# A change to a kernel

A Trainium2 kernel in raw Bass. Each change is traced through the code before it is run; then its result is given, and at the end why.

## The inputs

From the reference program:

~~~python
kernel_name = 'mk_seq_postln_d1_jaxref_r8_39df27'
_drawn_inputs = setup_inputs
def setup_inputs(seed: int=0):
    np.random.seed(seed)
    _w = jnp.asarray
    def _L0_attn_setup():
        import jax, jax.numpy as jnp
        import numpy as np
        D_MODEL = 128
        NUM_HEADS = 16
        D_K = D_MODEL // NUM_HEADS
        ROPE_THETA = 10000.0
        def _apply_rope(t):
            S, dk = (t.shape[-2], t.shape[-1])
            inv_freq = 1.0 / ROPE_THETA ** (jnp.arange(0, dk, 2) / dk)
            angles = jnp.outer(jnp.arange(S), inv_freq)
            cos = jnp.repeat(jnp.cos(angles), 2, axis=-1).astype(t.dtype)
            sin = jnp.repeat(jnp.sin(angles), 2, axis=-1).astype(t.dtype)
            t_even = t[..., 0::2]
            t_odd = t[..., 1::2]
            t_rot = jnp.stack([-t_odd, t_even], axis=-1).reshape(t.shape)
            return t * cos + t_rot * sin
        key = jax.random.key(seed)
        kx, kq, kk, kv, ko = jax.random.split(key, 5)
        B, S = (4, 256)
        std = (2.0 / (D_MODEL + D_MODEL)) ** 0.5
        def w(k):
            return jax.random.truncated_normal(k, -3.0, 3.0, (D_MODEL, D_MODEL), jnp.float32) * std
        return {'x': jax.random.normal(kx, (B, S, D_MODEL), jnp.float32), 'Wq': w(kq), 'Wk': w(kk), 'Wv': w(kv), 'Wo': w(ko)}
    _L0_attn_in = _L0_attn_setup()
    def _L0_ffn_setup():
        import jax, jax.numpy as jnp
        import numpy as np
        B, S, H, E, F = (2, 256, 128, 8, 512)
        key = jax.random.key(seed)
        k1, k2, k3, k4 = jax.random.split(key, 4)
        h = jax.random.normal(k1, (B, S, H), dtype=jnp.float32)
        Wr = jax.random.normal(k2, (H, E), dtype=jnp.float32) / np.sqrt(H)
        W1 = jax.random.normal(k3, (E, H, F), dtype=jnp.float32) / np.sqrt(H)
        W2 = jax.random.normal(k4, (E, F, H), dtype=jnp.float32) / np.sqrt(F)
        return {'h': h, 'Wr': Wr, 'W1': W1, 'W2': W2}
    _L0_ffn_in = _L0_ffn_setup()
    _d = {'L0_attn_x': _L0_attn_in['x'], 'L0_attn_Wq': _L0_attn_in['Wq'], 'L0_attn_Wk': _L0_attn_in['Wk'], 'L0_attn_Wv': _L0_attn_in['Wv'], 'L0_attn_Wo': _L0_attn_in['Wo'], 'L0_ffn_Wr': _L0_ffn_in['Wr'], 'L0_ffn_W1': _L0_ffn_in['W1'], 'L0_ffn_W2': _L0_ffn_in['W2']}
    _x0 = _d['L0_attn_x']
    _d['L0_attn_x'] = jax.random.normal(jax.random.fold_in(jax.random.key(seed), 1), (4, 1024, 128), dtype=_x0.dtype)
    del _x0
    return _d
def setup_inputs(seed=0):
    import zlib
    import numpy as np
    out = dict(_drawn_inputs(seed))
    spreads = {}
    factors = {}
    for name, (base, spread) in spreads.items():
        noise = np.random.default_rng([zlib.crc32(name.encode()), seed]).standard_normal(out[name].shape)
        drawn = base * np.exp(spread * noise) if base else spread * noise
        out[name] = jnp.asarray(drawn.astype(out[name].dtype))
    for name, factor in factors.items():
        out[name] = (out[name] * factor).astype(out[name].dtype)
    return out
~~~

## The kernel

This version passes the check below. Parts that the changes do not touch are left out, as marked.

~~~python
from contextlib import ExitStack
import numpy as np
import concourse.bass as bass
from concourse import mybir
F32 = mybir.dt.float32
BF16 = mybir.dt.bfloat16
U32 = mybir.dt.uint32
ALU = mybir.AluOpType
ACT = mybir.ActivationFunctionType
AX = mybir.AxisListType
P = 128
D = 128
H = 16
DK = D // H
G = 4
NG = H // G
NEG = -3.0e38
EPS = 1e-5
SHIFT_AT = 96
SLOTS = 3
RING = 4
def score_items():
    out = []
    for half in range(2):
        for j in range(4 * half + 4):
            w = 512 - max(0, P * j - 512 * half)
            out += [(half, j, (0, 1, 2, 3))] if w <= 256 else [(half, j, (0, 1)), (half, j, (2, 3))]
    return out
def max_items():
    out = []
    for i in range(8):
        if i < 2:
            out.append((0, i, (0, 1, 2, 3)))
        elif i < 4:
            out += [(0, i, (0, 1)), (0, i, (2, 3))]
        else:
            out += [(1, i, (h,)) for h in range(G)]
    return out
E_ITEMS = score_items()
M_ITEMS = max_items()
NE, NM = len(E_ITEMS), len(M_ITEMS)
M_HALF = sum(1 for m in M_ITEMS if m[0] == 0)
E_HALF = sum(1 for e in E_ITEMS if e[0] == 0)
DIAGONAL = [j >= 4 * half for half, j, _ in E_ITEMS]
PV_GROUPS = sorted({(half, j) for half, j, _ in E_ITEMS})
PV_LAST = [max(n for n, e in enumerate(E_ITEMS) if e[:2] == g) for g in PV_GROUPS]
GROUP_OF = [PV_GROUPS.index(e[:2]) for e in E_ITEMS]
PV_PARTS = [1 if j == 0 else GROUP_OF.count(n) for n, (_, j) in enumerate(PV_GROUPS)]
NPV = len(PV_GROUPS)
IN_SLOT = ("E", "M", "MT", "N", "P", "AT", "O", "XT", "LG", "CT", "D")
LEAD = 7
M_FIXED = 120
LN_STEPS, CHOICE_STEPS, RANK_STEPS = 6, 24, 16
def maxima_of(db, g):
    items = [("M", db, g, m) for m in range(NM)]
    return items[:M_HALF + 3] + [("MT", db, g, 0)] + items[M_HALF + 3:]
def frame(db, g, maxima, extra, start=0, stop=NE, late=0):
    e_work = [0 if e < start + late else (512 - max(0, P * j - 512 * half)) * len(heads)
              for e, (half, j, heads) in enumerate(E_ITEMS[:stop])]
    m_work = [P * (M_ITEMS[m][1] + 1) * len(M_ITEMS[m][2]) + M_FIXED if kind == "M" else M_FIXED
              for kind, _, _, m in maxima]
    steps, n = [], 0
    for e in range(start, stop):
        share = sum(e_work[start:e + 1]) / sum(e_work[start:])
        while n < len(maxima) and sum(m_work[:n + 1]) <= share * sum(m_work) + 1:
            steps.append(maxima[n])
            n += 1
        steps.append(("E", db, g, e))
        steps += extra.get(e, [])
    return steps
def output_steps(db, g, first):
    before = {} if first else {2: [("C", *unit_before(db, g), 1)], 4: [("N", *unit_before(db, g), 1)]}
    if (db, g) == (1, 1):
        before[NE - 1] = [("MT", 1, 2, 1)]
    if not first and (db, g) != (0, 2):
        before[1] = [("MT", db, g, 1)]
    return {8: [("C", db, g, 0)], 10: [("N", db, g, 0)], **before}
def unit_before(db, g):
    return (db, g - 1) if g else (db - 1, NG - 1)
def merge(*plans):
    out = {}
    for plan in plans:
        for e, steps in plan.items():
            out[e] = out.get(e, []) + steps
    return out
def projection_plan():
    p = lambda *ms: [("P", 1, 0, m) for m in ms]
    split = lambda which, i: [("G", 1, which, i)]
    return {0: p(0), 1: p(1), 2: p(2), 4: split(0, 0), 5: p(3) + split(0, 1), 6: split(0, 2), 7: p(4) + split(0, 3),
            8: split(0, 4) + [("SQ", 1, 0, 0)], 9: split(1, 0), 10: split(1, 1), 11: split(1, 2) + p(5),
            12: split(1, 3), 13: split(1, 4) + [("SQ", 1, 0, 1), ("SK", 1, 0, 0)]}
def ending(db):
    one = lambda kind, m=0: (kind, db, 0, m)
    ln = [one("L", i) for i in range(LN_STEPS)]
    choice = [one("R", i) for i in range(CHOICE_STEPS)]
    rank = [one("K", i) for i in range(RANK_STEPS)]
    scatter = [one("S", t) for t in range(8)]
    frame0 = {5: [one("AT")], 7: [one("O")], 8: ln[0:3], 11: ln[3:5], 13: ln[5:6], 15: [one("XT")], 16: [one("LG")],
              17: choice[0:6], 18: choice[6:12], 19: choice[12:18]}
    frame1 = merge({0: choice[18:24], 2: [one("CT")], 17: [one("F")]},
                   {3 + i: rank[4 * i:4 * i + 4] for i in range(4)}, {7 + t: [scatter[t]] for t in range(8)})
    return frame0, frame1
def laid(*units):
    return [("V", 1, g, 0) for g in units]
def numbered(steps):
    out, n = [], 0
    steps = steps + [("D", 0, 0, i) for i in range(-sum(x[0] in IN_SLOT for x in steps) % SLOTS)]
    for step in steps:
        out.append((*step, n))
        n += step[0] in IN_SLOT
    return out, n
def units_2_3(last):
    if last:
        weights = {5: [("W2", 0, 0, 0)]}
        return frame(0, 2, maxima_of(0, 3), merge(output_steps(0, 2, False), weights)) + frame(0, 3, [], output_steps(0, 3, False))
    return (frame(0, 2, maxima_of(0, 3), merge(output_steps(0, 2, False), projection_plan()))
            + frame(0, 3, maxima_of(1, 0), merge(output_steps(0, 3, False), {
                0: [("SK", 1, 1, 0)], 6: laid(0), 7: laid(1), 8: laid(2), 10: [("SK", 1, 2, 0)]}), late=3))
def units_0_1():
    end0, end1 = ending(0)
    own = {6: [("SK", 1, 3, 0)], 8: laid(3)}
    return (frame(1, 0, maxima_of(1, 1), merge(output_steps(1, 0, False), end0, own))
            + frame(1, 1, maxima_of(1, 2), merge(output_steps(1, 1, False), end1)))
def steps_before():
    steps = [("P", 1, 0, m) for m in range(3)] + [("G", 1, 0, i) for i in range(5)] + [("SQ", 1, 0, 0)]
    steps += [("P", 1, 0, 3), ("P", 1, 0, 4)] + [("G", 1, 1, i) for i in range(5)] + [("SQ", 1, 0, 1)]
    steps += [("SK", 1, g, 0) for g in range(NG)] + [("P", 1, 0, 5)] + laid(*range(NG))
    first, second = maxima_of(1, 0), maxima_of(1, 1)
    extra = output_steps(1, 0, True)
    steps += first[:M_HALF + LEAD]
    steps += frame(1, 0, first[M_HALF + LEAD:], extra, stop=E_HALF)
    steps += second[:3] + [("MT", 1, 0, 1)] + second[3:LEAD]
    steps += frame(1, 0, second[LEAD:], extra, start=E_HALF)
    steps += frame(1, 1, maxima_of(1, 2), output_steps(1, 1, False))
    return numbered(steps)
def steps_of_batch(last):
    if not last:
        return numbered([("X", 1, 0, 0)] + units_2_3(False) + units_0_1())
    one = lambda kind, m=0: (kind, 0, 0, m)
    end = [("C", 0, NG - 1, 1), ("N", 0, NG - 1, 1), one("AT"), one("O")] + [one("L", i) for i in range(LN_STEPS)]
    end += [one("XT"), one("LG")] + [one("R", i) for i in range(CHOICE_STEPS)] + [one("CT")]
    end += [one("K", i) for i in range(RANK_STEPS)] + [one("S", t) for t in range(8)]
    return numbered(units_2_3(True) + end)
def build(nc, x, Wq, Wk, Wv, Wo, Wr, W1, W2, cos, sin, out):
    B, S, _ = x.shape
    E, _, F = W1.shape
    NT = S // P
    FC = F // P
    T = B * NT
    NTILES = 2 * T + E
    REGION = (T + 1) * P
    RT, RT_CNT = CHOICE_STEPS + RANK_STEPS, 17
    DW = D + 2
    SCALE = float(DK) ** -0.5
    assert S == 1024 and D == P and F == 512 and E == 8
    before, n_before = steps_before()
    body, n_body = steps_of_batch(False)
    tail, _ = steps_of_batch(True)
    assert n_before % SLOTS == 0 and n_body % SLOTS == 0
    ctx = ExitStack()
    with ctx:
        def sb(name, shape, dt=F32):
            return ctx.enter_context(nc.sbuf_tensor(name, shape, dt))
        def sem(name):
            return ctx.enter_context(nc.semaphore(name))
        slot = [ctx.enter_context(nc.psum_tensor(f"slot{i}", [P, 2, 512], F32)) for i in range(SLOTS)]
        opsum = [ctx.enter_context(nc.psum_tensor(f"opsum{i}", [P, 512], F32)) for i in range(2)]
        ident = sb("ident", [P, P])
        identb = sb("identb", [P, P], BF16)
        maskb = sb("maskb", [P, P], BF16)
        before_b = sb("before_b", [P, P], BF16)
        onesb = sb("onesb", [P, P], BF16)
        neg_half = sb("neg_half", [P, NT])
        blank = sb("blank", [P, NTILES - 2 * T + E, DW])
        counts = sb("counts", [P, NTILES], mybir.dt.int32)
# ... lines 176 to 185 left out
        x_rows = nc.dram_tensor("x_rows", ((E + 1) * REGION, DW), F32).ap()
        y_rows = nc.dram_tensor("y_rows", ((NTILES + E) * P, D), F32).ap()
        w2s = sb("w2s", [P, E, FC, D])
        attention = ctx.enter_context(ExitStack())
        def sb(name, shape, dt=F32):
            return attention.enter_context(nc.sbuf_tensor(name, shape, dt))
# ... lines 192 to 196 left out
        wide_rope = sb("wide_rope", [P, NT * DW])
# ... lines 198 to 227 left out
        q_dram = nc.dram_tensor("q_dram", (B, H, 3, DK, S), BF16).ap()
        k_dram = nc.dram_tensor("k_dram", (B, H, 5, DK, S), BF16).ap()
# ... lines 230 to 239 left out
        vaug_done = sem("vaug_done")
        split_chain = sem("split_chain")
        parts_out = sem("parts_out")
        stack_in = [sem(f"stack_in{g}") for g in range(NG)]
        mparts_done = sem("mparts_done")
# ... lines 245 to 260 left out
        x1_kept = sem("x1_kept")
        x1_free = sem("x1_free")
        run_zero = sem("run_zero")
        x1_done = sem("x1_done")
# ... lines 265 to 275 left out
        N_TABLE = 17 + E
        N_CONSTS = 16 + 2 * NG
        phase = ctx.enter_context(ExitStack())
        block = phase.enter_context(nc.Block())
        def sections(eng, do):
            do(-1, before)
            with eng.Fori(0, B - 1) as b:
                do(b, body)
            do(B - 1, tail)
        def slot_of(b, n):
            if isinstance(b, int) and b < 0:
                return n % SLOTS, n // SLOTS
            return n % SLOTS, n_before // SLOTS + n // SLOTS + b * (n_body // SLOTS)
        def taken(eng, b, steps, kind, db, g, m):
            n = next(x[4] for x in steps if x[:4] == (kind, db, g, m))
            s, used = slot_of(b, n)
            eng.wait_ge(left[s], used + 1)
        def place(heads, h, w):
            return h % 2, (h // 2) * w if len(heads) == G else 0
        def width(half, j):
            return 512 - max(0, P * j - 512 * half)
        def tokens(b):
            return slice(NT * b, NT * b + NT) if isinstance(b, int) else bass.ds(b * NT, NT)
        def bc(s_):
            return s_.unsqueeze(2).to_broadcast([P, s_.shape[1], D])
        def norm_squares(pool, k, y, sq):
            pool.wait_ge(dve_chain, 4 * k + 3)
            nc.gpsimd.tensor_tensor(sq, y, y, ALU.mult).then_inc(ln_sq, 1)
        def norm_power(pool, k):
            pool.wait_ge(ln_var, k + 1)
            nc.gpsimd.tensor_tensor(stat[:, 3, :], stat[:, 0, :], neg_half[:, :], ALU.pow).then_inc(ln_pow, 1)
# ... lines 307 to 324 left out
        def split_step(eng, ops, bb, which, m):
            if m:
                eng.wait_ge(split_chain, 5 * (2 * bb + which) + m)
            if m == 0:
                ops.tensor_tensor(rope, tcos[:, :], tsin[:, :], ALU.add).then_inc(split_chain, 1)
            elif m == 2:
                ops.tensor_tensor(rest[:, :], rope, parts[:, which, 0, :], ALU.subtract).then_inc(split_chain, 1)
            else:
                ops.tensor_tensor(parts[:, which, 2, :], rest[:, :], parts[:, which, 1, :], ALU.subtract
                                  ).then_inc(split_chain, 1)
        @block.sync
        def _(sp):
# ... lines 337 to 343 left out
            def store_parts(bb, which):
                sp.wait_ge(split_chain, 5 * (2 * bb + which + 1))
                dram = (q_dram, k_dram)[which]
                for at in range(dram.shape[2]):
                    sp.dma_start(dram[bb, :, at], parts[:, which, at % 3, :]).then_inc(parts_out, 16)
            def load_stack(bb, g):
                sp.wait_ge(parts_out, 128 * bb + 128)
                heads = slice(G * g, G * g + G)
                for r in range(3):
                    rows = slice(3 * DK * r, 3 * DK * (r + 1))
                    q_src = q_dram[bb, heads].rearrange("h n d s -> (n d) h s")
                    for half in range(2):
                        sp.dma_start(stq[g][rows, half, :, :],
                                     q_src[:, :, 512 * half:512 * half + 512]).then_inc(stack_in[g], 16)
                    sp.dma_start(stk[g][rows, :, :],
                                 k_dram[bb, heads, r:r + 3].rearrange("h n d s -> (n d) h s")).then_inc(stack_in[g], 16)
            def shift_rows(u, g, half):
                sp.wait_ge(mparts_done, 2 * u + half + 1)
                for part in range(3):
                    sp.dma_start(stq[g][SHIFT_AT + part:SHIFT_AT + part + 1, half, :, :],
                                 mparts[:, half, part, :]).then_inc(mrow_in[half], 16)
# ... lines 365 to 368 left out
            def section(b, steps):
                for kind, db, g, m, n in steps:
                    if kind == "SQ":
                        store_parts(b + db, m)
                    if kind == "SK":
                        if steps is before:
                            sp.wait_ge(zeroed[g], 2)
                        else:
                            sp.wait_ge(pv_done, 1 + NPV * (NG * b + g + 1))
                        load_stack(b + db, g)
                    if kind == "MT":
                        shift_rows(NG * (b + db) + g, g, m)
                    if kind == "W2":
                        sp.wait_ge(pv_done, 1 + NPV * (NG * b + 2))
                        sp.dma_start(w2s[:, :, :, :], W2.rearrange("e (c p) h -> p e c h", p=P)).then_inc(w2_in, 16)
# ... lines 384 to 389 left out
        def _(pe):
# ... lines 391 to 393 left out
            def pv_group(b, steps, db, g, n, part):
# ... lines 395 to 398 left out
                if part == 0:
                    taken(pe, b, steps, "E", db, g, PV_LAST[n])
                if first == 0 and DIAGONAL[PV_LAST[n]]:
                    pe.wait_ge(masked, sum(DIAGONAL) * u + sum(DIAGONAL[:PV_LAST[n] + 1]))
# ... lines 403 to 414 left out
            def fill(b, steps, kind, db, g, m, n):
                s, used = slot_of(b, n)
                ps = slot[s]
                if not (steps is before and n < SLOTS):
                    pe.wait_ge(left[s], used)
                at = lambda t: ps[:, t // 4, P * (t % 4):P * (t % 4) + P]
                if kind == "P" and m == 0:
                    for t in range(NT):
                        src = xall[:, t, :] if steps is before else xnext[:, t, :]
                        if steps is not before and t == 0:
                            pe.wait_ge(xnext_done, b + 1)
                        mm = nc.tensor.transpose(at(t), src, ident[:, :])
                elif kind == "P":
                    if m == 1:
                        taken(pe, b, steps, "P", 1, 0, 0)
                        pe.wait_ge(w_in, 96)
                        pe.wait_ge(wrot, 4)
# ... lines 432 to 440 left out
                elif kind == "M":
                    half, i, heads = M_ITEMS[m]
                    if m == 0:
                        pe.wait_ge(stack_in[g], 16 * 9 * (b + db + 1))
                        if steps is before and g == 0:
                            pe.wait_ge(consts, N_CONSTS)
                    keys = P * (i + 1)
                    for h in heads:
                        for c in range(0, keys, 512):
# ... lines 450 to 452 left out
                            mm = nc.tensor.matmul(ps[:, bank, col:col + w], stq[g][0:SHIFT_AT, half, h, P * (i % 4):P * (i % 4) + P],
                                                  stk[g][0:SHIFT_AT, h, c:c + w], start=True, stop=not diag,
                                                  skip_group_check=True)
                            if diag:
                                mm = nc.tensor.matmul(ps[:, bank, col + w - P:col + w], identb[:, :], maskb[:, :],
                                                      start=False, stop=True, skip_group_check=True)
                elif kind == "MT":
                    taken(pe, b, steps, "M", db, g, NM - 1 if m else M_HALF - 1)
                    mm = nc.tensor.transpose(ps[0:16, 0, 0:P], negm[:, g % 2, m, :], ident[:, :])
                elif kind == "E":
# ... lines 463 to 475 left out
                elif kind == "AT":
                    taken(pe, b, steps, "N", 0, NG - 1, 1)
                    for t in range(NT):
                        mm = nc.tensor.transpose(at(t), attn[:, t, :], ident[:, :])
# ... lines 480 to 483 left out
                elif kind == "LG":
                    taken(pe, b, steps, "XT", 0, 0, 0)
                    pe.wait_ge(wr_in, 16)
                    for t in range(NT):
# ... lines 488 to 495 left out
                elif kind == "O":
                    taken(pe, b, steps, "AT", 0, 0, 0)
                    for t in range(NT):
                        mm = nc.tensor.matmul(at(t), attnT[:, P * t:P * t + P], wo[:, :], start=True, stop=True,
                                              skip_group_check=True)
                if kind == "D":
                    pe.sem_inc(filled[s], 1)
                else:
                    mm.then_inc(filled[s], 1)
            def section(b, steps):
                waiting = []
                for kind, db, g, m, n in steps:
                    if kind == "C":
                        while waiting and waiting[0] < (db, g, NPV if m else 4):
                            pv_group(b, steps, *waiting.pop(0))
                    if kind not in IN_SLOT:
                        continue
                    if kind == "E":
                        while waiting:
                            wdb, wg, group, part = waiting[0]
                            item = PV_LAST[group]
                            late = part == 1 or DIAGONAL[item] and PV_PARTS[group] == 1
                            if NE * (NG * (db - wdb) + g - wg) + m - item < 2 + late:
                                break
                            pv_group(b, steps, *waiting.pop(0))
                    fill(b, steps, kind, db, g, m, n)
                    if kind == "E":
                        if m in PV_LAST:
                            group = PV_LAST.index(m)
                            waiting += [(db, g, group, part) for part in range(PV_PARTS[group])]
                for group in waiting:
                    pv_group(b, steps, *group)
            sections(pe, section)
        @block.scalar
        def _(act):
            act.sem_inc(osb_done, 2)
            def section(b, steps):
                for kind, db, g, m, n in steps:
                    s, used = slot_of(b, n)
                    flat = slot[s][:, :, :].rearrange("p a c -> p (a c)")
                    if kind == "P" and m == 0:
                        act.wait_ge(filled[s], used + 1)
                        nc.scalar.activation(xT[:, :], flat, ACT.Copy).then_inc(left[s], 1)
                    if kind == "P" and m == 5:
                        act.wait_ge(filled[s], used + 1)
                        if steps is not before:
                            act.wait_ge(vaug_done, NG * (b + 1))
                        nc.scalar.activation(vraw[:, :, :].rearrange("p a c -> p (a c)"), flat,
                                             ACT.Copy).then_inc(left[s], 1)
                    if kind == "E":
                        half, j, heads = E_ITEMS[m]
                        if not (steps is before and g == 0 and m < RING):
                            e = m - RING
                            act.wait_ge(pv_done, 2 + NPV * (NG * (b + db) + g + e // NE) + GROUP_OF[e % NE])
                        act.wait_ge(filled[s], used + 1)
                        wide = width(half, j) * len(heads) // 2
                        nc.scalar.activation(probs[m % RING][:, :, 0:wide], slot[s][:, :, 0:wide], ACT.Exp,
                                             scale=SCALE).then_inc(left[s], 1)
                    if kind == "C":
                        act.wait_ge(pv_done, 1 + NPV * (NG * (b + db) + g) + (NPV if m else 4))
                        nc.scalar.activation(osb[:, m, :], opsum[m][:, :], ACT.Copy).then_inc(osb_done, 1)
                    if kind == "G" and m in (1, 3):
                        act.wait_ge(split_chain, 5 * (2 * (b + db) + g) + m)
                        nc.scalar.activation(parts[:, g, m // 2, :], rope if m == 1 else rest[:, :],
                                             ACT.Copy).then_inc(split_chain, 1)
                    if kind == "R" and m == 2:
                        act.wait_ge(rt_chain, RT * b + 2)
                        nc.scalar.activation(rt[1][:, :, :], rt[0][:, :, :], ACT.Exp).then_inc(rt_exp, 1)
                    if kind == "XT":
                        act.wait_ge(x1_done, b + 1)
                        nc.scalar.activation(x1[1][:, :, 0:D], x1[0][:, :, 0:D], ACT.Copy).then_inc(x1_twin, 1)
                    if kind in ("AT", "XT"):
                        act.wait_ge(filled[s], used + 1)
                        nc.scalar.activation(attnT[:, :], flat, ACT.Copy).then_inc(left[s], 1)
            sections(act, section)
        @block.vector
        def _(dve):
            two_ones = float(np.array([0x3F803F80], np.uint32).view(np.float32)[0])
            keys = [stk[g].rearrange("p h k -> p (h k)").bitcast(F32) for g in range(NG)]
            def stack_keys(g):
                nc.vector.memset(keys[g], 0.0).then_inc(keys_zeroed, 1)
                dve.wait_ge(keys_zeroed, g + 1)
                nc.vector.memset(keys[g][SHIFT_AT:SHIFT_AT + 3, :], two_ones).then_inc(zeroed[g], 1)
            stack_keys(0)
            dve.wait_ge(w_in, 96)
            for w, r in ((wq, wqr), (wk, wkr)):
                pair = w[:, :].rearrange("p (c two) -> p c two", two=2)
                rot = r[:, :].rearrange("p (c two) -> p c two", two=2)
                nc.vector.tensor_scalar(rot[:, :, 0], pair[:, :, 1], -1.0, None, ALU.mult).then_inc(wrot, 1)
                nc.vector.tensor_copy(rot[:, :, 1], pair[:, :, 0]).then_inc(wrot, 1)
            def section(b, steps):
                for kind, db, g, m, n in steps:
                    s, used = slot_of(b, n)
                    ps = slot[s]
                    flat = ps[:, :, :].rearrange("p a c -> p (a c)")
                    if kind == "P" and 1 <= m < 5:
                        dve.wait_ge(filled[s], used + 1)
                        if m in (1, 3) and not (steps is before and m == 1):
                            which = (m - 3) // 2
                            dve.wait_ge(split_chain, 5 * (2 * (b + db) + which) + 1)
                        if m % 2:
                            nc.vector.tensor_tensor(tcos[:, :], flat, cosT[:, :], ALU.mult).then_inc(left[s], 1)
                        else:
                            nc.vector.tensor_tensor(tsin[:, :], flat, sinT[:, :], ALU.mult).then_inc(left[s], 1)
                    if kind == "SQ" and steps is before and m == 1:
                        for unit in range(1, NG):
                            stack_keys(unit)
                    if kind == "G" and m % 2 == 0 and steps is before:
                        if m == 0:
                            taken(dve, b, steps, "P", 1, 0, 2 * g + 1)
                            taken(dve, b, steps, "P", 1, 0, 2 * g + 2)
                        split_step(dve, nc.vector, b + db, g, m)
                    if kind == "M":
                        half, i, heads = M_ITEMS[m]
                        dve.wait_ge(filled[s], used + 1)
                        keys = P * (i + 1)
                        out_ = negm[:, g % 2, half, :].rearrange("p (j a q) -> p a j q", a=2, j=2)
                        q = i % 4
                        if len(heads) == G:
                            src = ps[:, :, 0:2 * keys].rearrange("p a (j k) -> p a j k", j=2)
                            dst = out_[:, :, :, q]
                        elif len(heads) == 2:
                            src = ps[:, :, 0:keys]
                            dst = out_[:, :, heads[0] // 2, q]
                        else:
                            src = flat[:, 0:keys]
                            dst = out_[:, heads[0] % 2, heads[0] // 2, q:q + 1]
                        nc.vector.tensor_reduce(dst, src, AX.X, ALU.max, negate=True).then_inc(left[s], 1)
                    if kind == "MT":
                        dve.wait_ge(filled[s], used + 1)
                        if not (steps is before and g == 0):
                            dve.wait_ge(mparts_done, 2 * (NG * (b + db) + g - 1) + m + 1)
                        nc.vector.tensor_copy(mrow[:, m, :], ps[0:16, 0, 0:P]).then_inc(left[s], 1)
                    if kind == "N":
                        u = NG * (b + db) + g
                        dve.wait_ge(filled[s], used + 1)
                        view = ps[:, 0, :].rearrange("p (t h c) -> p t h c", t=4, h=G)
                        nc.vector.reciprocal(rsum[:, m, :, :], view[:, :, :, DK]).then_inc(dve_recip, 1)
                        dve.wait_ge(dve_recip, 2 * u + m + 1)
                        nc.vector.tensor_tensor(
                            attn[:, 4 * m:4 * m + 4, G * DK * g:G * DK * (g + 1)].rearrange("p t (h c) -> p t h c", h=G),
                            view[:, :, :, 0:DK], rsum[:, m, :, :].unsqueeze(3).to_broadcast([P, 4, G, DK]),
                            ALU.mult).then_inc(left[s], 1)
                    if kind == "O":
                        dve.wait_ge(filled[s], used + 1)
                        nc.vector.tensor_tensor(res, ps[:, :, :].rearrange("p a (c d) -> p (a c) d", d=D),
                                                xall[:, tokens(b), :], ALU.add).then_inc(left[s], 1)
                    if kind == "L":
                        if m == 0:
                            taken(dve, b, steps, "O", 0, 0, 0)
                        layer_norm(dve, b, res, sq, m)
                        if m == LN_STEPS - 1:
                            dve.wait_ge(x1_free, b + 1)
                            nc.vector.tensor_tensor(x1[0][:, :, 0:D], res, bc(stat[:, 3, :]), ALU.mult).then_inc(x1_done, 1)
                    if kind == "LG":
                        dve.wait_ge(filled[s], used + 1)
                        nc.vector.tensor_copy(rt[0][:, :, :].rearrange("p t e -> p (t e)"), ps[:, 0, 0:NT * E]
                                              ).then_inc(left[s], 1)
                    if kind == "R":
                        if m == 0:
                            taken(dve, b, steps, "LG", 0, 0, 0)
                        choose(b, m)
                        if m == 0:
                            dve.wait_ge(x1_done, b + 1)
                            settled()
                            nc.vector.tensor_copy(xall[:, tokens(b), :], x1[0][:, :, 0:D]).then_inc(x1_kept, 1)
                    if kind == "CT":
                        dve.wait_ge(filled[s], used + 1)
                        nc.vector.tensor_copy(before_it[:, :, :, :].rearrange("p w t e -> p (w t e)"),
                                              ps[:, 0, 0:2 * NT * E]).then_inc(left[s], 1)
                    if kind == "K":
                        if m == 0:
                            taken(dve, b, steps, "CT", 0, 0, 0)
                        rank(b, m)
                    if kind == "X":
                        dve.wait_ge(x_rest_in, 16)
                        dve.wait_ge(vaug_done, NG * (b + 1))
                        settled()
                        nc.vector.tensor_copy(xnext[:, :, :], xall[:, tokens(b + 1), :]).then_inc(xnext_done, 1)
                    if kind == "D":
                        dve.wait_ge(filled[s], used + 1)
                        dve.sem_inc(left[s], 1)
            def settled():
                dve.sem_inc(dve_settled, 1)
            def over_experts(s_):
                return s_.unsqueeze(2).to_broadcast([P, s_.shape[1], E])
            def over_tiles(s_):
                return s_.unsqueeze(1).to_broadcast([P, NT, E])
# ... lines 684 to 749 left out
                def step(ins):
                    done[0] += 1
                    ins.then_inc(table_done, 1)
                    dve.wait_ge(table_done, done[0])
# ... lines 754 to 790 left out
        def _(pool):
            pool.sem_inc(x1_free, 1)
            nc.gpsimd.memset(ident[:, :], 0.0).then_inc(ident_done, 1)
            pool.wait_ge(ident_done, 1)
            nc.gpsimd.affine_select(out=ident[:, :], in_=ident[:, :], compare_op=ALU.not_equal, fill=1.0, base=0,
                                    pattern=[[-1, P]], channel_multiplier=1).then_inc(ident_done, 1)
            for g in range(NG):
                nc.gpsimd.memset(stq[g][:, :, :, :].rearrange("p a h q -> p (a h q)").bitcast(F32), 0.0
                                 ).then_inc(zeroed[g], 1)
            nc.gpsimd.memset(maskb[:, :], 0.0).then_inc(consts, 1)
            pool.wait_ge(consts, 1)
            nc.gpsimd.affine_select(out=maskb[:, :], in_=maskb[:, :], compare_op=ALU.is_ge, fill=NEG, base=0,
                                    pattern=[[-1, P]], channel_multiplier=1).then_inc(consts, 1)
            pool.wait_ge(ident_done, 2)
            nc.gpsimd.tensor_copy(identb[:, :], ident[:, :]).then_inc(consts, 1)
            nc.gpsimd.memset(neg_half[:, :], -0.5).then_inc(consts, 1)
            nc.gpsimd.memset(blank[:, :, :], 0.0).then_inc(consts, 1)
            nc.gpsimd.memset(onesb[:, :], 1.0).then_inc(consts, 1)
            nc.gpsimd.memset(before_b[:, :], 1.0).then_inc(consts, 1)
            nc.gpsimd.iota(counts[:, :], [[1, NTILES]], base=0, channel_multiplier=0).then_inc(consts, 1)
            nc.gpsimd.iota(y_row[:, :, :], [[T * P, 2], [P, NT]], base=0, channel_multiplier=1).then_inc(consts, 1)
            pool.wait_ge(consts, 9)
            nc.gpsimd.iota(blank[:, :, D].bitcast(U32), [[P, NTILES - 2 * T + E]], base=2 * T * P,
                           channel_multiplier=1).then_inc(consts, 1)
            nc.gpsimd.affine_select(out=before_b[:, :], in_=before_b[:, :], compare_op=ALU.is_gt, fill=0.0, base=0,
                                    pattern=[[1, P]], channel_multiplier=-1).then_inc(consts, 1)
            nc.gpsimd.tensor_copy(tile_no[:, :], counts[:, :]).then_inc(consts, 1)
            nc.gpsimd.tensor_copy(y_of[:, :, :], y_row[:, :, :]).then_inc(consts, 1)
            pool.wait_ge(consts, 13)
            nc.gpsimd.tensor_scalar(first_rows[:, :], tile_no[:, 0:E], float(REGION), 0.0, ALU.mult, ALU.add
                                    ).then_inc(consts, 1)
            nc.gpsimd.tensor_scalar(rev[:, :], tile_no[:, 0:E], -1.0, float(E), ALU.mult, ALU.add
                                    ).then_inc(consts, 1)
            nc.gpsimd.memset(tinfo[:, :, :], 0).then_inc(consts, 1)
            for g in range(NG):
                nc.gpsimd.memset(vaug[g][:, :, :, :], 0.0).then_inc(consts, 1)
            pool.wait_ge(consts, 16 + NG)
            for g in range(NG):
                nc.gpsimd.memset(vaug[g][:, :, :, DK:DK + 1], 1.0).then_inc(consts, 1)
            pool.wait_ge(consts, N_CONSTS)
            def settled():
                pool.sem_inc(pool_settled, 1)
            def lay_v(g):
                settled()
                nc.gpsimd.tensor_copy(vaug[g][:, :, :, 0:DK],
                                      vraw[:, :, G * DK * g:G * DK * (g + 1)].rearrange("p t (h c) -> p t h c", h=G)
                                      ).then_inc(vaug_done, 1)
            def split_max(u, first, m):
                if not first:
                    pool.wait_ge(mrow_in[m], 48 * u)
                k = 3 * (2 * u + m)
                a, r, p = mrow[:, m, :], mrest[:, m, :], mparts[:, m]
                settled()
                nc.gpsimd.tensor_copy(p[:, 0, :], a).then_inc(max_chain, 1)
                pool.wait_ge(max_chain, k + 1)
                nc.gpsimd.tensor_tensor(r, a, p[:, 0, :], ALU.subtract).then_inc(max_chain, 1)
                nc.gpsimd.tensor_tensor(p[:, 1, :], a, p[:, 0, :], ALU.subtract).then_inc(max_chain, 1)
                pool.wait_ge(max_chain, k + 3)
                nc.gpsimd.tensor_tensor(p[:, 2, :], r, p[:, 1, :], ALU.subtract).then_inc(mparts_done, 1)
            def section(b, steps):
                for kind, db, g, m, n in steps:
                    if kind == "G" and m % 2 == 0 and steps is not before:
                        if m == 0:
                            taken(pool, b, steps, "P", 1, 0, 2 * g + 2)
                            pool.wait_ge(parts_out, 128 * (b + db))
                        split_step(pool, nc.gpsimd, b + db, g, m)
                    if kind == "V":
                        if (steps is before or steps is body) and g == 0:
                            taken(pool, b, steps, "P", 1, 0, 5)
                        if steps is not before:
                            pool.wait_ge(pv_done, 1 + NPV * (NG * b + g + 1))
                        lay_v(g)
                    if kind == "MT":
                        taken(pool, b, steps, "MT", db, g, m)
                        split_max(NG * (b + db) + g, steps is before and g == 0, m)
                    if kind == "E" and DIAGONAL[m]:
                        half, j, heads = E_ITEMS[m]
                        taken(pool, b, steps, "E", db, g, m)
                        w = width(half, j)
                        if len(heads) == G:
                            v = probs[m % RING][:, :, 0:2 * w].rearrange("p a (j q) -> p a j q", j=2)[:, :, :, 0:P]
                            pattern = [[0, 2], [0, 2], [1, P]]
                        else:
                            v = probs[m % RING][:, :, 0:P]
                            pattern = [[0, 2], [1, P]]
                        settled()
                        nc.gpsimd.affine_select(out=v, in_=v, compare_op=ALU.is_ge, fill=0.0, base=0,
                                                pattern=pattern, channel_multiplier=-1).then_inc(masked, 1)
                    if kind == "L" and m == 3:
                        norm_squares(pool, b, res, sq)
                    if kind == "L" and m == 5:
                        norm_power(pool, b)
                    if kind == "S":
                        if m == 0:
                            pool.wait_ge(rt_chain, RT * b + RT)
                            settled()
                            pool.wait_ge(x1_twin, b + 1)
                            settled()
                        for k in range(2):
                            nc.gpsimd.indirect_dma_start(
                                x_rows, bass.IndirectOffsetOnAxis(ap=xr[:, k, m:m + 1], axis=0), x1[k][:, m, :], None
                            ).then_inc(scattered, 16)
                    if kind == "F":
                        pool.wait_ge(scattered, 16 * 2 * NT * (b + 1))
                        pool.sem_inc(x1_free, 1)
            sections(pool, section)
        phase.close()
        attention.close()
        experts = ctx.enter_context(ExitStack())
        def sb(name, shape, dt=F32):
            return experts.enter_context(nc.sbuf_tensor(name, shape, dt))
        XB, SB = 8, 4
        xin = [sb(f"xin{i}", [P, DW]) for i in range(XB)]
        xinT = [sb(f"xinT{i}", [P, P]) for i in range(SB)]
        hid = [sb(f"hid{i}", [P, F]) for i in range(SB)]
        w1e = [sb(f"w1e{i}", [P, F]) for i in range(SB)]
        y = [sb(f"y{i}", [P, D]) for i in range(SB)]
        yk = [sb(f"yk{b}", [P, 2, NT, D]) for b in range(B)]
        stats = sb("stats", [P, B, 4, NT])
        x_ps = [opsum[i][:, 0:P] for i in range(2)]
        hid_ps = [slot[i // 2][:, i % 2, :] for i in range(SB)]
        y_ps = [slot[2][:, i, 0:D] for i in range(2)]
# ... lines 913 to 930 left out
        def tile_loop(eng, step, last):
            assert NTILES % XB == 0 and XB % SB == 0
            for k in range(XB):
                step(k, k % XB, k // XB)
            with eng.Fori(1, NTILES // XB) as i:
                for u in range(XB):
                    step(XB * i + u, u, i)
            for k in range(NTILES, NTILES + last):
                step(k, k % XB, k // XB)
        def there(k):
            return not isinstance(k, int) or 0 <= k < NTILES
        def after_first(k, n):
            return not isinstance(k, int) or k >= n
        @block.sync
        def _(sp):
# ... lines 946 to 948 left out
            def step(k, u, r):
                row = sp.value_load(tinfo[0:1, 1, bass.ds(k, 1)], min_val=0, max_val=(E + 1) * REGION - P)
                if after_first(k, XB):
                    sp.wait_ge(y_stored[u % SB], 16 * (XB // SB * (r - 1) + u // SB + 1))
                sp.dma_start(xin[u][:, :], x_rows[bass.ds(row, P), :]).then_inc(tile_in[u], 16)
# ... lines 954 to 968 left out
            def expert(k):
                return pe.value_load(tinfo[0:1, 0, bass.ds(k, 1)], min_val=0, max_val=E - 1)
            def turn_x(k, u, r):
                pe.wait_ge(tile_in[u], 16 * (r + 1))
                if after_first(k, 2):
                    pe.wait_ge(xT_out, k - 1)
                nc.tensor.transpose(x_ps[u % 2], xin[u][:, 0:D], ident[:, :]).then_inc(x_turned, 1)
            def first(k, u):
                pe.wait_ge(xT_out, k + 1)
                pe.wait_ge(w1_there, k + 1)
                if after_first(k, SB):
                    pe.wait_ge(hid_out, k - SB + 1)
                for c in range(FC):
                    mm = nc.tensor.matmul(hid_ps[u % SB][:, P * c:P * c + P], w1e[u % SB][:, P * c:P * c + P],
                                          xinT[u % SB][:, :], start=True, stop=True, skip_group_check=True)
                mm.then_inc(hid_made, 1)
            def second(k, u):
                e = expert(k)
                pe.wait_ge(hid_out, k + 1)
                if after_first(k, 2):
                    pe.wait_ge(y_out, k - 1)
                for c in range(FC):
                    mm = nc.tensor.matmul(y_ps[u % 2], hid[u % SB][:, P * c:P * c + P], w2s[:, bass.ds(e, 1), c, :],
                                          start=(c == 0), stop=(c == FC - 1))
                mm.then_inc(y_made, 1)
            def step(k, u, r):
                if there(k):
                    turn_x(k, u, r)
                if there(k - 1):
                    first(k - 1, (u - 1) % XB)
                if there(k - 2):
                    second(k - 2, (u - 2) % XB)
            tile_loop(pe, step, 2)
        @block.scalar
        def _(act):
            act.wait_ge(we_in, 16)
            def step(k, u, r):
                if there(k):
                    e = act.value_load(tinfo[0:1, 0, bass.ds(k, 1)], min_val=0, max_val=E - 1)
                    if after_first(k, SB):
                        act.wait_ge(hid_made, k - SB + 1)
                        act.sem_inc(act_settled, 1)
                    nc.scalar.activation(w1e[u % SB][:, :], w1s[:, bass.ds(e, 1), :].rearrange("p e f -> p (e f)"),
                                         ACT.Copy).then_inc(w1_there, 1)
                if there(k - 2):
                    act.wait_ge(hid_made, k - 1)
                    nc.scalar.activation(hid[(u - 2) % SB][:, :], hid_ps[(u - 2) % SB], ACT.Relu).then_inc(hid_out, 1)
            tile_loop(act, step, 2)
            for b in range(B):
                act.wait_ge(mixed, 4 * b + 4)
                nc.scalar.activation(yk[b][:, 0], yk[b][:, 1], ACT.Square).then_inc(squared, 1)
        @block.vector
        def _(dve):
            def step(k, u, r):
                if there(k):
                    dve.wait_ge(x_turned, k + 1)
                    nc.vector.tensor_copy(xinT[u % SB][:, :], x_ps[u % 2]).then_inc(xT_out, 1)
                if there(k - 2):
                    v = (u - 2) % XB
                    dve.wait_ge(y_made, k - 1)
                    if after_first(k - 2, SB):
                        stored = XB // SB * (r - (u < 2)) + v // SB
                        dve.wait_ge(y_stored[v % SB], 16 * stored)
                    nc.vector.tensor_scalar(y[v % SB][:, :], y_ps[v % 2], xin[v][:, D + 1:D + 2], None, ALU.mult
                                            ).then_inc(y_out, 1)
# ... lines 1034 to 1058 left out
            def step(k, u, r):
                pool.wait_ge(y_out, k + 1)
                pool.sem_inc(pool_settled, 1)
                nc.gpsimd.indirect_dma_start(
                    y_rows, bass.IndirectOffsetOnAxis(ap=xin[u][:, D:D + 1].bitcast(U32), axis=0), y[u % SB][:, :], None
                ).then_inc(y_stored[u % SB], 16)
            tile_loop(pool, step, 0)
            def power(b):
                pool.wait_ge(ln_var, B + b + 1)
                nc.gpsimd.tensor_tensor(stats[:, b, 3, :], stats[:, b, 0, :], neg_half[:, :], ALU.pow
                                        ).then_inc(ln_pow, 1)
# ... lines 1070 to 1077 left out
def rope_tables(S):
    inv = (1.0 / 10000.0 ** (np.arange(0, DK, 2, dtype=np.float32) / np.float32(DK))).astype(np.float32)
    angles = np.outer(np.arange(S, dtype=np.float32), inv).astype(np.float32)
    lay = lambda t: np.ascontiguousarray(np.tile(np.repeat(t.astype(np.float32), 2, axis=-1).T, (H, 1)))
    return lay(np.cos(angles)), lay(np.sin(angles))
_INS = ["L0_attn_x", "L0_attn_Wq", "L0_attn_Wk", "L0_attn_Wv", "L0_attn_Wo", "L0_ffn_Wr", "L0_ffn_W1", "L0_ffn_W2"]
def kernel(**inputs):
# ... lines 1085 to 1087 left out
    B, S, _ = inputs["L0_attn_x"].shape
# ... lines 1089 to 1091 left out
    for name, a in given.items():
        arrays[f"in_{name}_dram"] = a
        args.append(nc.dram_tensor(f"in_{name}_dram", a.shape, mybir.dt.from_np(a.dtype), kind="ExternalInput").ap())
    out = nc.dram_tensor("out_0_dram", (B, S, D), F32, kind="ExternalOutput").ap()
# ... lines 1096 to 1099 left out
~~~

## The check

Each version is built for the chip and then run in the instruction-level simulator with its race detector on. The run must end, and the outputs must be finite and agree with the reference within bounds. A version can fail by a data race, a semaphore race, a deadlock, NaN or inf, wrong values, a read of memory that it has not written, or a refusal by the build. The simulator fills memory that was never written with NaN and refuses most reads of bytes that still belong to an earlier tile. The race detector takes semaphore waits and drains, with what follows from them, as order. Queue order serves between TensorE's matmuls and transposes, except in the row-tile case below; on another engine it does not order a compute instruction's write after an earlier compute instruction's read, whatever the distance. It also counts as data races, when nothing orders them, two engines on one PSUM bank and 32-partition quadrant, reads included; two matmuls from different row tiles of one tiling mode into one bank and quadrant; and two Pool instructions in which different Q7 cores both read or both write the same 16 partitions, the cores being counted from each operand's start partition. A wait on an engine's compute instruction covers its earlier compute instructions. Most reads of SBUF or PSUM bytes last written under another tensor's name are refused, padding included.

## Change 1, to the kernel above

~~~diff
--- before.py
+++ after.py
@@ -48,7 +48,7 @@
 PV_PARTS = [1 if j == 0 else GROUP_OF.count(n) for n, (_, j) in enumerate(PV_GROUPS)]
 NPV = len(PV_GROUPS)
 IN_SLOT = ("E", "M", "MT", "N", "P", "AT", "O", "XT", "LG", "CT", "D")
-LEAD = 7
+LEAD, LATE = 7, 6
 M_FIXED = 120
 LN_STEPS, CHOICE_STEPS, RANK_STEPS = 6, 24, 16
 def maxima_of(db, g):
@@ -86,8 +86,8 @@
 def projection_plan():
     p = lambda *ms: [("P", 1, 0, m) for m in ms]
     split = lambda which, i: [("G", 1, which, i)]
-    return {0: p(0), 1: p(1), 2: p(2), 4: split(0, 0), 5: p(3) + split(0, 1), 6: split(0, 2), 7: p(4) + split(0, 3),
-            8: split(0, 4) + [("SQ", 1, 0, 0)], 9: split(1, 0), 10: split(1, 1), 11: split(1, 2) + p(5),
+    return {0: p(0), 1: p(1), 2: p(2), 3: split(0, 0), 4: split(0, 1), 5: split(0, 2), 7: split(0, 3) + p(3),
+            8: split(0, 4) + [("SQ", 1, 0, 0)] + p(4), 9: split(1, 0), 10: split(1, 1), 11: split(1, 2) + p(5),
             12: split(1, 3), 13: split(1, 4) + [("SQ", 1, 0, 1), ("SK", 1, 0, 0)]}
 def ending(db):
     one = lambda kind, m=0: (kind, db, 0, m)
@@ -115,7 +115,7 @@
         return frame(0, 2, maxima_of(0, 3), merge(output_steps(0, 2, False), weights)) + frame(0, 3, [], output_steps(0, 3, False))
     return (frame(0, 2, maxima_of(0, 3), merge(output_steps(0, 2, False), projection_plan()))
             + frame(0, 3, maxima_of(1, 0), merge(output_steps(0, 3, False), {
-                0: [("SK", 1, 1, 0)], 6: laid(0), 7: laid(1), 8: laid(2), 10: [("SK", 1, 2, 0)]}), late=3))
+                0: [("SK", 1, 1, 0)], 6: laid(0), 7: laid(1), 8: laid(2), 10: [("SK", 1, 2, 0)]}), late=LATE))
 def units_0_1():
     end0, end1 = ending(0)
     own = {6: [("SK", 1, 3, 0)], 8: laid(3)}
@@ -555,6 +555,8 @@
                         act.wait_ge(pv_done, 1 + NPV * (NG * (b + db) + g) + (NPV if m else 4))
                         nc.scalar.activation(osb[:, m, :], opsum[m][:, :], ACT.Copy).then_inc(osb_done, 1)
                     if kind == "G" and m in (1, 3):
+                        if m == 1 and steps is not before:
+                            act.wait_ge(parts_out, 128 * (b + db))
                         act.wait_ge(split_chain, 5 * (2 * (b + db) + g) + m)
                         nc.scalar.activation(parts[:, g, m // 2, :], rope if m == 1 else rest[:, :],
                                              ACT.Copy).then_inc(split_chain, 1)
@@ -600,8 +602,10 @@
                     if kind == "SQ" and steps is before and m == 1:
                         for unit in range(1, NG):
                             stack_keys(unit)
-                    if kind == "G" and m % 2 == 0 and steps is before:
+                    if kind == "G" and (m == 0 or m % 2 == 0 and steps is before):
                         if m == 0:
+                            if steps is not before:
+                                dve.wait_ge(x1_free, b + 1)
                             taken(dve, b, steps, "P", 1, 0, 2 * g + 1)
                             taken(dve, b, steps, "P", 1, 0, 2 * g + 2)
                         split_step(dve, nc.vector, b + db, g, m)
@@ -849,10 +853,7 @@
                 nc.gpsimd.tensor_tensor(p[:, 2, :], r, p[:, 1, :], ALU.subtract).then_inc(mparts_done, 1)
             def section(b, steps):
                 for kind, db, g, m, n in steps:
-                    if kind == "G" and m % 2 == 0 and steps is not before:
-                        if m == 0:
-                            taken(pool, b, steps, "P", 1, 0, 2 * g + 2)
-                            pool.wait_ge(parts_out, 128 * (b + db))
+                    if kind == "G" and m in (2, 4) and steps is not before:
                         split_step(pool, nc.gpsimd, b + db, g, m)
                     if kind == "V":
                         if (steps is before or steps is body) and g == 0:
~~~

### Trace

1. The diff, hunk by hunk.
- `LEAD, LATE = 7, 6` adds a constant.
- `projection_plan` moves the `G` steps of which=0 to positions 3, 4, 5, 7, 8. `P` 3 goes to position 7 and `P` 4 to position 8, while which=1 stays at 9 to 13.
- `late=LATE` moves the maxima in `frame(0, 3, ...)`.
- ACT gains the `parts_out` wait at `G` m=1.
- DVE takes `G` m=0 in the body, with a wait on `x1_free` and on both products.
- Pool keeps m=2 and m=4 and loses m=0 with its `parts_out` wait.
- Buffers touched are `rope`, `rest`, `parts`, `tcos` and `tsin`; the semaphore is `split_chain`.

2. Frame placement with `LATE`. For e<6 the share is 0, and the first maximum's work of 632 exceeds 1, so no maximum is placed before E6. All 23 come later. `numbered` gives every engine the same slot numbers and pads to a multiple of 3. `SK` 1,0 at position 13 of the previous frame precedes M 0 of (1,0). This closes.

3. Does DVE have its inputs for which=0? `P` 1 and `P` 2 are at positions 1 and 2, and `G`(0,0) is at 3. The two `taken` waits cover m=1 and m=2, and DVE's own writes of `tcos` and `tsin` increment those `left` semaphores. For which=1, `P` 3 is at 7 and `P` 4 at 8, both before position 9. This closes.

4. `tcos` reuse. `P` 3 waits `split_chain` >= 10(b+1)+1, which `G`(0,0) at position 3 on the same queue supplies. `P` 1 waits 10(b+1)-4, the previous batch's which=1 m=0. There is no deadlock.

5. The `x1_free` wait. Pool gives 1 at the start and 1 at each `F`. Body b=0 needs 1. Body b=1 needs 2, which `F` of body 0 gives, and the last body needs one per earlier `F`. Those come in earlier sections, so the wait is met. How `rope` lies in `wide_rope` is in lines left out.

6. The `parts_out` wait that left Pool. ACT m=1 waits 128(b+1) before it writes `parts[:, g, 0]`. Pool m=2 waits `split_chain` 5k+2 and so follows ACT m=1; m=4 follows again. The overwrites of `parts` keep their order against the old stores. This closes.

7. Legality. `rope` is written by a DVE `tensor_tensor` add of two SBUF operands, as in the `before` section. Nothing touches PSUM.

8. Is the DVE write of `rope` for which=1 ordered after Pool's read of `rope` for which=0? The reader is `tensor_tensor(rest[:, :], rope, parts[:, which, 0, :], ALU.subtract)` on Pool at position 5. The writer is `tensor_tensor(rope, tcos[:, :], tsin[:, :], ALU.add)` on DVE at position 9. `split_step` waits only `if m:`, so m=0 waits on nothing in `split_chain`. The `x1_free` value predates this body's splits. The two `taken` waits name DVE's own products. Under the old code Pool itself ran m=2, m=4 and the next m=0 through its chain of waits. The direct order is gone.

9. An indirect order must be tested. E work: E0..E5 sum to 5120, E6..E15 are 1024 each, and the total is 18432. M work: half 0 is 5840, half 1 is 15232, and the MT 120, in all 21192.
- Before E7 the share is 7168/18432, giving 8241. MT ends at 8240, so it sits before E7.
- Before E8 the limit is about 9419, so one more maximum, M9 (9000), is placed.
- Before E9 the limit is 10597, so M10 (9760) is placed.

10. The slot sequence from E7 is E7 = a, `P`3 = a+1, M9 = a+2, E8 = a+3, `P`4 = a+4, M10 = a+5, E9 = a+6. Then DVE meets `G`(1,0). DVE's last outside wait is `filled` for M10. With 3 slots, PE needed `left` of M9 for M10, `left` of `P`3 for `P`4, and `left` of E7 for E8. The newest ACT work so covered is the exp of E7.

11. ACT's `G`(0,3), which waits 5k+3 and so covers Pool's m=2, comes after that E7 exp. It is therefore not covered. ACT's `G`(0,1) at position 4 is before E7, so ACT's read of `rope` is ordered.

12. Can Pool reach DVE another way? `DIAGONAL` holds for E0..E5 and E14..E19. The `masked` increment of E5 precedes `G`(0,2) on Pool, and the next is at E14. Pool's MT before E7 increments `mparts_done`, but DVE reads that only at a later MT, in the next frame. SP's shift after it feeds unit 3's `E` items. The C and N steps at 8 and 10 do not help: C is after E8 on ACT, and N comes after `G`(1,0). `pv_group` is partly left out; its printed waits are on `E` slots and `masked`. No path exists in printed lines.

13. Consequence: Pool's read of `rope` in (0,2) and DVE's write in (1,0) are unordered. The Trainium skill's overview page says engines run in parallel and synchronize only through semaphores, so lateness in practice gives no order.

14. The same gap reaches `split_chain`. Pool's `G`(0,4) adds the fifth increment of which=0, and DVE's `G`(1,0) can add one before it. SP's wait for `5 * (2 * bb + which + 1)` could then be met with `parts[:, 0, 2]` not yet written. That is a semaphore race from the same missing wait.

15. Forecast. Two faults share one instruction, DVE's `G`(1,0) in the first body trip. Its write to `rope` happens before its increment, so the data race should be met first, and the semaphore race is the close alternative. Everything else closes. A detector that judges increments first would name the other class.

Verdict before the run: it fails with a data race (chance of passing: 6 in 100).

### Result

The version failed with a data race.

~~~text
RaceCondition: Single-core race (core 0)
WRITE(wide_rope) without proper synchronization with prior op READ(wide_rope) which is Pool instruction #94, but this WRITE is only synchronized with Pool instructions through #93.
Prior Instruction I-5427 :  PL TensorTensor wait:S[split_chain]>=R[Pool_tmp_5424] out=[dt.float32@rest_set:[[1024, 128], [1, 1024]]] in=[dt.float32@wide_rope_set:[[1040, 128], [1, 1024]], dt.bfloat16@parts_set:[[6144, 128], [1, 1024]]] op=AluOpType.subtract  update:S[split_chain]++1
Current Instruction I-4434 : DVE TensorTensor wait:S[left1]>=R[DVE_tmp_4425] out=[dt.float32@wide_rope_set:[[1040, 128], [1, 1024]]] in=[dt.float32@tcos_set:[[1024, 128], [1, 1024]], dt.float32@tsin_set:[[1024, 128], [1, 1024]]] op=AluOpType.add  update:S[split_chain]++1
  Fil
~~~

## Trying a fix

Steps 8 and 13 found it: Pool instruction #94 is `G`(0,2) reading `rope` in `wide_rope`, and DVE I-4434 is `G`(1,0) overwriting it. DVE must wait for all five `split_chain` increments of the preceding split, which also closes step 14. The message's tail is cut.

~~~diff
--- before.py
+++ after.py
@@ -607,4 +607,5 @@
                             if steps is not before:
                                 dve.wait_ge(x1_free, b + 1)
+                                dve.wait_ge(split_chain, 5 * (2 * (b + db) + g))
                             taken(dve, b, steps, "P", 1, 0, 2 * g + 1)
                             taken(dve, b, steps, "P", 1, 0, 2 * g + 2)
~~~

At `G`(1,0) the count 10(b+1)+5 needs Pool's fifth increment, which follows its read of `rope`; SP's counted increments also precede DVE's next one. At `G`(0,0) the count 10(b+1) needs the previous batch's ten. Every awaited step stands earlier in the plan, so no cycle is visible. The remaining risk is a fault hidden behind this race, perhaps an alias of `wide_rope` or the maxima moved by `LATE`. Chance of passing: 85 in 100.

The patched version passed the check.

The pass confirms that the wait for `5 * (2 * (b + db) + g)` cures the race in the simulator; the patched version was not run on a chip. DVE's split of which=1 can no longer overlap Pool's m=4 of which=0, an overlap that step 14 rules out anyway. The same wait at `G`(0,0) is not proven necessary. The forecast's alias of `wide_rope` was a guess at left-out lines; no such fault showed.

## Why change 1 failed

A write to a shared scratch buffer needs order after its last reader, and between engines only semaphores give it, as the Trainium skill's overview page states. Before the change Pool's own m=4 wait, through ACT's m=3, had m=2 complete before Pool issued the next m=0. A chip could overwrite `rope` while a late Pool still reads it; not run.

The trace in hindsight. Steps 8 to 12 decided it: the lost Pool chain, then the indirect paths through slots, `masked` and `mparts_done`. One false number, in step 9: "M10 (9760)". M10 is the first i=5 item and costs 888, so the sum is 9888; it still fits under 10597, and the placement stands. Step 2 is false where it says that no maximum is placed before E6: at e=6 the limit is already 1024/13312 of 21192, plus 1, about 1631, so M0 (632) stands between E5 and E6; `SK` 1,0 still precedes it. Step 12 leans on the partly left-out `pv_group`; the message's "through #93" supports its finding. The second fault of step 14, the early `split_chain` increment, was not reported; the patched version closes it with the same added wait.

To carry over. When a step of a chain moves to another engine, check that its write is still ordered after the last readers of its shared scratch buffer, directly or through other semaphores. Check also that its increment of the chain semaphore is ordered after each wait that must not count it, or after the increments which that wait counts. Here Pool's own waits and queue order supplied both.
